# A change to a kernel

A Trainium2 kernel in raw Bass. Each change is traced through the code before it is run; then its result is given, and at the end why.

## The inputs

From the reference program:

~~~python
kernel_name = 'mk_seq_postln_d1_jaxref_r4_1a34f2'
~~~

The reference program's inputs, by name, type and shape:

~~~text
L0_attn_x: float32 [4, 1024, 256]
L0_attn_Wq: float32 [256, 256]
L0_attn_Wk: float32 [256, 256]
L0_attn_Wv: float32 [256, 256]
L0_attn_Wo: float32 [256, 256]
L0_ffn_ln_w: float32 [256]
L0_ffn_ln_b: float32 [256]
L0_ffn_router_w: float32 [256, 8]
L0_ffn_gate_w: float32 [8, 256, 512]
L0_ffn_up_w: float32 [8, 256, 512]
L0_ffn_down_w: float32 [8, 512, 256]
L0_ffn_sh_gate: float32 [256, 512]
L0_ffn_sh_up: float32 [256, 512]
L0_ffn_sh_down: float32 [512, 256]
~~~

## The kernel

This version passes the check below. Parts that the changes do not touch are left out, as marked.

~~~python
from contextlib import ExitStack
import itertools
import concourse.bass as bass
from concourse import mybir
import numpy as np
F32 = mybir.dt.float32
BF16 = mybir.dt.bfloat16
I32 = mybir.dt.int32
ALU = mybir.AluOpType
ACT = mybir.ActivationFunctionType
X = mybir.AxisListType.X
P = 128
BATCH, SEQ, D = 4, 1024, 256
HEADS = 16
DK = D // HEADS
TOKENS = BATCH * SEQ
DC = D // P
BLOCK = 512
BT = BLOCK // P
BLOCKS = TOKENS // BLOCK
TILES = TOKENS // P
# ... lines 22 to 24 left out
UNITS = BATCH * GROUPS
# ... lines 26 to 34 left out
EXPERTS = 8
INNER = 512
IC = INNER // P
REGION = TOKENS + P
SLOTS = TILES + EXPERTS - 1
RECORD = D + 16
def wait(eng, semaphore, value):
    if not isinstance(value, int) or value > 0:
        eng.wait_ge(semaphore, value)
def stand(eng, marker):
    eng.sem_inc(marker, 1)
class Bufs:
# ... lines 47 to 50 left out
    def ps(self, name, shape, dtype=F32):
        return self.ctx.enter_context(self.nc.psum_tensor(name, shape, dtype))
    def sem(self, name):
        return self.ctx.enter_context(self.nc.semaphore(name))
def project(nc, io, keep, scratch):
# ... lines 56 to 58 left out
    with ExitStack() as ctx:
        b = Bufs(nc, ctx)
        w_qk = b.sb("w_qk", [P, 2, DC, D])
        w_v = b.sb("w_v", [P, DC, D])
# ... lines 63 to 68 left out
        qk_ps = b.ps("qk_ps", [P, 2, 2, BLOCK])
        sined_ps = b.ps("sined_ps", [P, 2, BLOCK])
        v_ps = b.ps("v_ps", [P, 2, 2, D])
# ... lines 72 to 80 left out
        dve_stood, pool_stood = b.sem("dve_stood"), b.sem("pool_stood")
# ... lines 82 to 142 left out
        def _(act):
            def high(k):
                act.wait_ge(rot_ready, k + 1)
                wait(act, stored[k % RING], 16 * GROUPS * (k // RING))
                nc.scalar.copy(parts[:, k % RING, 0], rot[:, k % 2]).then_inc(high_ready, 1)
            def mid(k):
                act.wait_ge(rest_ready, k + 1)
                nc.scalar.copy(parts[:, k % RING, 1], rest[:, k % 2]).then_inc(mid_ready, 1)
            def keep_v(k):
# ... lines 152 to 155 left out
                nc.scalar.copy(dst.rearrange("p g t e -> p t g e"),
# ... lines 157 to 212 left out
    both = np.stack([cos * scale, sin * scale, cos, sin], axis=1).astype(np.float32)
# ... lines 214 to 217 left out
class Unit:
# ... lines 219 to 223 left out
    def exists(self):
        return not isinstance(self.i, int) or self.i < UNITS
# ... lines 226 to 256 left out
def attend(nc, io, keep, scratch):
# ... lines 258 to 264 left out
    with ExitStack() as ctx:
# ... lines 266 to 279 left out
        scores_ps = b.ps("scores_ps", [P, 2, 2, BLOCK])
        max_ps = b.ps("max_ps", [P, 2, BLOCK])
        out_ps = b.ps("out_ps", [P, BLOCK])
        turn_ps = b.ps("turn_ps2", [P, BT, P])
# ... lines 284 to 294 left out
        pool_stood = b.sem("pool_stood")
        block = ctx.enter_context(nc.Block())
        @block.sync
        def _(sp):
# ... lines 299 to 314 left out
            def store_heads(u, c):
                if isinstance(u.i, int) and u.i < 0:
# ... lines 317 to 334 left out
        def _(pe):
# ... lines 336 to 373 left out
            def times_v(u, s):
                if isinstance(u.i, int) and u.i < 0:
# ... lines 376 to 390 left out
            def turn_out(u, c):
                if isinstance(u.i, int) and u.i < 0:
# ... lines 393 to 428 left out
        def _(act):
# ... lines 430 to 436 left out
            def copy_out(u, c):
                if isinstance(u.i, int) and u.i < 0:
# ... lines 439 to 441 left out
                nc.scalar.copy(out_t[:, c], out_ps[:]).then_inc(out_copied, 1)
# ... lines 443 to 448 left out
            def load_weights(u):
                if isinstance(u.i, int) or u.slot == 1:
# ... lines 451 to 471 left out
        def _(dve):
# ... lines 473 to 489 left out
            def normalise(u, c):
                if isinstance(u.i, int) and u.i < 0:
# ... lines 492 to 517 left out
        def _(pool):
# ... lines 519 to 526 left out
            def group_v(u):
# ... lines 528 to 530 left out
                stand(pool, pool_stood)
                nc.gpsimd.tensor_copy(v_ones[:, u.slot, :, :, :DK],
                                      v_all[:, u.i].rearrange("p t (h d) -> p t h d", h=GROUP)).then_inc(v_grouped, 1)
            def split_neg(u):
# ... lines 535 to 539 left out
                stand(pool, pool_stood)
# ... lines 541 to 544 left out
                stand(pool, pool_stood)
# ... lines 546 to 548 left out
            def drop_later_keys(u, s):
                c, mt, n0 = steps[s]
                pool.wait_ge(exp_done, 2 * (STEPS * u.i + s) + 2)
                stand(pool, pool_stood)
# ... lines 553 to 567 left out
def by_batch(eng, step):
    step(0)
    with eng.Fori(1, BATCH - 1) as batch:
        step(batch)
    step(BATCH - 1)
def feed(nc, io, keep, scratch, out):
    ident, wo_t, gate_w, up_w, down_w = keep["ident"], keep["wo_t"], keep["gate"], keep["up"], keep["down"]
    ROW_RING, SUM_RING, CONSTS = 3, 3, 14
    with ExitStack() as ctx:
# ... lines 577 to 579 left out
        sh_down = b.sb("sh_down_sb", [P, IC, D])
        router = b.sb("router_sb", [P, DC, EXPERTS])
        ln_w = b.sb("ln_w_sb", [P, D])
        ln_b = b.sb("ln_b_sb", [P, D])
        res = b.sb("res", [P, 2, BT, D])
        heads = b.sb("heads_in", [P, 2, BT, GROUPS, GD])
        heads_t = b.sb("heads_t", [P, DC, BLOCK])
        x1 = b.sb("x1", [P, 2, BT, D])
        xf = b.sb("xf", [P, BT, D])
        xf_t = b.sb("xf_t", [P, 2, DC, BLOCK])
        row = b.sb("row", [P, 2, BT, RECORD])
        total = b.sb("total", [P, 2, BT, D])
        silu = b.sb("silu", [P, 2, INNER])
        hidden = b.sb("hidden", [P, 2, INNER])
        hidden_t = b.sb("hidden_t", [P, 2, INNER])
# ... lines 595 to 603 left out
        number = b.sb("number", [P, BT, EXPERTS])
        number_i = b.sb("number_i", [P, BT, EXPERTS], I32)
        first = b.sb("first", [P, BT])
        chosen = b.sb("chosen", [P, BT, EXPERTS])
        chosen_bf = b.sb("chosen_bf", [P, BT + 1, EXPERTS], BF16)
        rank = b.sb("rank", [P, BT, EXPERTS])
        place = b.sb("place", [P, BT])
        place_i = b.sb("place_i", [P, 2, BT], I32)
        rank_now = b.sb("rank_now", [P, BT])
        counts = b.sb("counts", [P, EXPERTS])
        before = b.sb("before", [P, P], BF16)
        ones = b.sb("ones", [P, P], BF16)
        token_i = b.sb("token_i", [P, BT], I32)
        token = b.sb("token", [P, 2, BT])
        tail_row = b.sb("tail_row", [P, RECORD])
        tail_token_i = b.sb("tail_token_i", [P, 1], I32)
        lane_i = b.sb("lane_i", [P, EXPERTS], I32)
        tail = b.sb("tail", [P, EXPERTS])
        tail_i = b.sb("tail_i", [P, EXPERTS], I32)
        ceil_i = b.sb("ceil_i", [P, EXPERTS], I32)
        tiles = b.sb("tiles", [P, EXPERTS])
        ones_e = b.sb("ones_e", [P, EXPERTS])
        ends = b.sb("ends", [P, EXPERTS])
        starts = b.sb("starts", [P, EXPERTS])
        slot_i = b.sb("slot_i", [P, SLOTS], I32)
        slot = b.sb("slot", [P, SLOTS])
        begun = b.sb("begun", [P, SLOTS, EXPERTS])
        owner = b.sb("owner", [P, SLOTS])
        base = b.sb("base", [P, SLOTS])
        owner_i = b.sb("owner_i", [P, SLOTS], I32)
        source_i = b.sb("source_i", [P, SLOTS], I32)
        rows = b.sb("rows_in", [P, ROW_RING, RECORD])
        sums = b.sb("sums_in", [P, SUM_RING, D])
        rows_t = b.sb("rows_t", [P, 2, D])
        target_i = b.sb("target_i", [P, 2], I32)
        final = b.sb("final", [P, 2, D])
        slot_stats = b.sb("slot_stats", [P, 6])
        slot_moments = b.sb("slot_moments", [P, 2, 2])
        slot_var = b.sb("slot_var", [P, 1])
        slot_rstd = b.sb("slot_rstd", [P, 2])
        front_ps = b.ps("front_ps", [P, DC, BLOCK])
# ... lines 645 to 651 stand in the diff
        const_step, vec_const = b.sem("const_step"), b.sem("vec_const")
        heads_turned, heads_t_kept = b.sem("heads_turned"), b.sem("heads_t_kept")
        wo_done, x1_made, xf_made = b.sem("wo_done"), b.sem("x1_made"), b.sem("xf_made")
        xf_turned, xf_t_kept = b.sem("xf_turned"), b.sem("xf_t_kept")
        routed, chosen_made, ranked, placed = (
            b.sem("routed"), b.sem("chosen_made"), b.sem("ranked"), b.sem("placed"))
        moments_made, rstd_made = b.sem("moments_made"), b.sem("rstd_made")
        pool_step = b.sem("pool_step")
        top_made, tanh_made, score_made, row_made, token_made = (
            b.sem("top_made"), b.sem("tanh_made"), b.sem("score_made"), b.sem("row_made"), b.sem("token_made"))
        rows_scattered = [b.sem("rows_scattered0"), b.sem("rows_scattered1")]
        sums_scattered = [b.sem("sums_scattered0"), b.sem("sums_scattered1")]
        row_tails_set, sum_tails_set = b.sem("row_tails_set"), b.sem("sum_tails_set")
        table_step, tables_made, tail_made = b.sem("table_step"), b.sem("tables_made"), b.sem("tail_made")
        rows_in = [b.sem(f"rows_in{r}") for r in range(ROW_RING)]
        sums_in = [b.sem(f"sums_in{r}") for r in range(SUM_RING)]
        rows_turned, rows_t_kept = b.sem("rows_turned"), b.sem("rows_t_kept")
        targets_made, slot_stats_made, slot_moments_made = (
            b.sem("targets_made"), b.sem("slot_stats_made"), b.sem("slot_moments_made"))
        slot_var_made, slot_rstd_made, final_made = (
            b.sem("slot_var_made"), b.sem("slot_rstd_made"), b.sem("final_made"))
        out_stored = [b.sem("out_stored0"), b.sem("out_stored1")]
        front_step = b.sem("front_step")
        gate_done, up_done, silu_made, hidden_made = (
            b.sem("gate_done"), b.sem("up_done"), b.sem("silu_made"), b.sem("hidden_made"))
        hidden_turned, hidden_t_kept, down_done, added = (
            b.sem("hidden_turned"), b.sem("hidden_t_kept"), b.sem("down_done"), b.sem("added"))
        block = ctx.enter_context(nc.Block())
        x_blocks = io["x"].rearrange("(n t p) d -> n p t d", t=BT, p=P)
        dve_stood, pool_stood = b.sem("dve_stood"), b.sem("pool_stood")
        VEC_STEPS = 16
        @block.sync
        def _(sp):
            def load(i, batch, odd):
                wait(sp, xf_made, i - 1)
                wait(sp, heads_turned, i - 1)
                sp.dma_start(res[:, odd], x_blocks[i]).then_inc(res_in[odd], 16)
                for g in range(GROUPS):
                    sp.dma_start(heads[:, odd, :, g], scratch["heads"][batch * GROUPS + g, odd].rearrange(
                        "p (t e) -> p t e", t=BT)).then_inc(heads_in[odd], 16)
            load(0, 0, 0)
            sp.dma_start(sh_gate[:], io["sh_gate"].rearrange("(c p) n -> p c n", p=P)).then_inc(ffn_in, 16)
            sp.dma_start(sh_up[:], io["sh_up"].rearrange("(c p) n -> p c n", p=P)).then_inc(ffn_in, 16)
            sp.dma_start(sh_down[:], io["sh_down"].rearrange("(c p) n -> p c n", p=P)).then_inc(ffn_in, 16)
            for e in range(EXPERTS):
                sp.dma_start(keep["down"][:, e], io["down_w"][e].rearrange("(c p) n -> p c n", p=P)).then_inc(
                    keep["down_in"], 16)
            def step(batch):
                load(2 * batch + 1, batch, 1)
                if not (isinstance(batch, int) and batch == BATCH - 1):
                    load(2 * batch + 2, batch + 1, 0)
            by_batch(sp, step)
            def load_rows(j):
                if j >= SLOTS:
                    return
                if j >= ROW_RING:
                    sp.wait_ge(rows_turned, j - ROW_RING + 1)
                    sp.wait_ge(targets_made, j - ROW_RING + 1)
                start = sp.value_load(source_i[0:1, j:j + 1], min_val=0, max_val=EXPERTS * REGION - P)
                sp.dma_start(rows[:, j % ROW_RING], scratch["rows"][bass.ds(start, P)]).then_inc(
                    rows_in[j % ROW_RING], 16)
            def load_sums(j):
                if j >= SLOTS:
                    return
                if j >= SUM_RING:
                    sp.wait_ge(added, TILES + j - SUM_RING + 1)
                start = sp.value_load(source_i[0:1, j:j + 1], min_val=0, max_val=EXPERTS * REGION - P)
                sp.dma_start(sums[:, j % SUM_RING], scratch["sums"][bass.ds(start, P)]).then_inc(
                    sums_in[j % SUM_RING], 16)
            sp.wait_ge(tables_made, 1)
            sp.wait_ge(row_tails_set, 16 * EXPERTS)
            for odd in range(2):
                sp.wait_ge(rows_scattered[odd], 16 * BT * BATCH)
            for j in range(ROW_RING):
                load_rows(j)
            sp.wait_ge(sum_tails_set, 16 * EXPERTS)
            for odd in range(2):
                sp.wait_ge(sums_scattered[odd], 16 * BT * BATCH)
# ... lines 730 to 735 left out
        def _(pe):
            def turn_heads(i, batch, odd):
                pe.wait_ge(heads_in[odd], 16 * GROUPS * (batch + 1))
                wait(pe, placed, i)
                for c in range(DC):
                    for t in range(BT):
                        last = nc.tensor.transpose(
                            front_ps[:, c, t * P:(t + 1) * P],
                            heads[:, odd, t, 2 * c:2 * c + 2].rearrange("p g e -> p (g e)"), ident[:])
                last.then_inc(heads_turned, 1)
            def times_wo(i, batch, odd):
                pe.wait_ge(heads_t_kept, i + 1)
                for t in range(BT):
                    for c in range(DC):
                        last = nc.tensor.matmul(front_ps[:, t // 2, t % 2 * D:(t % 2 + 1) * D],
# ... lines 751 to 753 left out
            def turn_xf(i, batch, odd):
                pe.wait_ge(xf_made, i + 1)
                for c in range(DC):
                    for t in range(BT):
                        last = nc.tensor.transpose(front_ps[:, c, t * P:(t + 1) * P],
                                                   xf[:, t, c * P:(c + 1) * P], ident[:])
                last.then_inc(xf_turned, 1)
            def route(i, batch, odd):
                pe.wait_ge(xf_t_kept, i + 1)
                for t in range(BT):
                    for c in range(DC):
                        last = nc.tensor.matmul(front_ps[:, 0, t * EXPERTS:(t + 1) * EXPERTS],
                                                xf_t[:, odd, c, t * P:(t + 1) * P], router[:, c],
                                                start=(c == 0), stop=(c == DC - 1))
                last.then_inc(routed, 1)
            def count_ranks(i, batch, odd):
                pe.wait_ge(chosen_made, i + 1)
                out = front_ps[:, 1, :(BT + 1) * EXPERTS].rearrange("p (t e) -> p t e", e=EXPERTS)
                nc.tensor.matmul(out, before[:], chosen_bf[:], start=True, stop=False)
                for t in range(BT):
                    last = nc.tensor.matmul(out[:, t + 1:], ones[:], chosen_bf[:, t].unsqueeze(1).to_broadcast(
                        [P, BT - t, EXPERTS]), start=False, stop=(t == BT - 1))
                last.then_inc(ranked, 1)
            def gate(i, t, odd):
                pe.wait_ge(xf_t_kept, i + 1)
                wait(pe, silu_made, BT * i + t - 1)
                for c in range(DC):
                    last = nc.tensor.matmul(gate_ps[:, t % 2], xf_t[:, odd, c, t * P:(t + 1) * P], sh_gate[:, c],
                                            start=(c == 0), stop=(c == DC - 1))
                last.then_inc(gate_done, 1)
            def up(i, t, odd):
                wait(pe, hidden_made, BT * i + t - 1)
                for c in range(DC):
                    last = nc.tensor.matmul(up_ps[:, t % 2], xf_t[:, odd, c, t * P:(t + 1) * P], sh_up[:, c],
                                            start=(c == 0), stop=(c == DC - 1))
                last.then_inc(up_done, 1)
            def turn_hidden(i, t):
                pe.wait_ge(hidden_made, BT * i + t + 1)
                wait(pe, hidden_t_kept, BT * i + t)
                for c in range(IC):
                    last = nc.tensor.transpose(hidden_ps[:, c * P:(c + 1) * P],
                                               hidden[:, t % 2, c * P:(c + 1) * P], ident[:])
# ... lines 796 to 804 stand in the diff
                for part in (turn_heads, times_wo, turn_xf, route, count_ranks):
                    part(n, batch, odd)
            def turn_rows(j):
                if j >= SLOTS:
                    return
                pe.wait_ge(rows_in[j % ROW_RING], 16 * (j // ROW_RING + 1))
                if j < 2:
                    pe.wait_ge(placed, BLOCKS)
                else:
                    pe.wait_ge(rows_t_kept, j - 1)
                for c in range(DC):
                    last = nc.tensor.transpose(front_ps[:, j % 2, c * P:(c + 1) * P],
                                               rows[:, j % ROW_RING, c * P:(c + 1) * P], ident[:])
                last.then_inc(rows_turned, 1)
            def expert_gate(j):
                if j >= SLOTS:
                    return
                e = pe.value_load(owner_i[0:1, j:j + 1], min_val=0, max_val=EXPERTS - 1)
                pe.wait_ge(rows_t_kept, j + 1)
                pe.wait_ge(silu_made, TILES + j - 1)
                for c in range(DC):
                    last = nc.tensor.matmul(gate_ps[:, j % 2], rows_t[:, j % 2, c * P:(c + 1) * P], gate_w[:, e, c],
                                            start=(c == 0), stop=(c == DC - 1))
                last.then_inc(gate_done, 1)
            def expert_up(j):
                if j >= SLOTS:
                    return
                e = pe.value_load(owner_i[0:1, j:j + 1], min_val=0, max_val=EXPERTS - 1)
                pe.wait_ge(hidden_made, TILES + j - 1)
                for c in range(DC):
                    last = nc.tensor.matmul(up_ps[:, j % 2], rows_t[:, j % 2, c * P:(c + 1) * P], up_w[:, e, c],
                                            start=(c == 0), stop=(c == DC - 1))
                last.then_inc(up_done, 1)
# ... lines 838 to 846 stand in the diff
                def front(part):
                    if nxt is not None:
                        part(i + 1, nxt, 1 - odd)
                gate(i, 0, odd)
                up(i, 0, odd)
                front(turn_heads)
                gate(i, 1, odd)
                turn_hidden(i, 0)
                up(i, 1, odd)
                front(times_wo)
                down(i, 0)
                gate(i, 2, odd)
                turn_hidden(i, 1)
                up(i, 2, odd)
                down(i, 1)
                gate(i, 3, odd)
                turn_hidden(i, 2)
                up(i, 3, odd)
                if nxt is None:
                    pe.wait_ge(tables_made, 1)
                    pe.wait_ge(keep["weights_in"], 16 * 2 * EXPERTS)
                    pe.wait_ge(keep["down_in"], 16 * EXPERTS)
                    turn_rows(0)
                    turn_rows(1)
                front(turn_xf)
                down(i, 2)
                if nxt is None:
                    expert_gate(0)
                turn_hidden(i, 3)
                if nxt is None:
                    expert_up(0)
                front(route)
                down(i, 3)
                front(count_ranks)
            def step(batch):
                block_step(2 * batch, 0, batch)
                last = isinstance(batch, int) and batch == BATCH - 1
                block_step(2 * batch + 1, 1, None if last else batch + 1)
            pe.wait_ge(const_step, CONSTS)
            pe.wait_ge(small_in, 16 * 3)
            front_alone(0, 0, 0)
            pe.wait_ge(ffn_in, 48)
            by_batch(pe, step)
            for j in range(SLOTS):
                expert_gate(j + 1)
                turn_hidden(BLOCKS, j)
                expert_up(j + 1)
                turn_rows(j + 2)
                expert_down(j)
        @block.scalar
        def _(act):
            act.dma_start(router[:], io["router_w"].rearrange("(c p) n -> p c n", p=P)).then_inc(small_in, 16)
            act.dma_start(ln_w[:], io["ln_w"].partition_broadcast(P)).then_inc(small_in, 16)
            act.dma_start(ln_b[:], io["ln_b"].partition_broadcast(P)).then_inc(small_in, 16)
            def keep_heads(i, batch, odd):
                act.wait_ge(heads_turned, i + 1)
                wait(act, wo_done, i)
                nc.scalar.copy(heads_t[:], front_ps[:]).then_inc(heads_t_kept, 1)
            def keep_xf(i, batch, odd):
                act.wait_ge(xf_turned, i + 1)
                wait(act, up_done, BT * (i - 1))
                nc.scalar.copy(xf_t[:, odd], front_ps[:]).then_inc(xf_t_kept, 1)
            def scale_rows(i, batch, odd):
                act.wait_ge(top_made, i + 1)
                nc.scalar.activation(score[:, 0], top[:], ACT.Tanh, scale=0.5).then_inc(tanh_made, 1)
                act.wait_ge(score_made, i + 1)
                wait(act, rows_scattered[odd], 16 * BT * batch)
                for t in range(BT):
                    last = nc.scalar.activation(row[:, odd, t, :D], xf[:, t], ACT.Copy, scale=score[:, 1, t:t + 1])
                last.then_inc(row_made, 1)
            def make_silu(i, t):
                act.wait_ge(gate_done, BT * i + t + 1)
                wait(act, hidden_made, BT * i + t - 1)
                nc.scalar.activation(silu[:, t % 2], gate_ps[:, t % 2], ACT.Silu).then_inc(silu_made, 1)
            def keep_hidden(i, t):
                act.wait_ge(hidden_turned, BT * i + t + 1)
                wait(act, down_done, BT * i + t - 1)
                nc.scalar.copy(hidden_t[:, t % 2], hidden_ps[:]).then_inc(hidden_t_kept, 1)
            def keep_rows(j):
                if j >= SLOTS:
                    return
                act.wait_ge(rows_turned, j + 1)
                if j >= 2:
                    act.wait_ge(up_done, TILES + j - 1)
                nc.scalar.copy(rows_t[:, j % 2], front_ps[:, j % 2, :D]).then_inc(rows_t_kept, 1)
            def block_step(i, odd, nxt):
                def front(part):
                    if nxt is not None:
                        part(i + 1, nxt, 1 - odd)
                make_silu(i, 0)
                front(keep_heads)
                make_silu(i, 1)
                keep_hidden(i, 0)
                make_silu(i, 2)
                keep_hidden(i, 1)
                make_silu(i, 3)
                keep_hidden(i, 2)
                if nxt is None:
                    keep_rows(0)
                    keep_rows(1)
                    make_silu(BLOCKS, 0)
                front(keep_xf)
                keep_hidden(i, 3)
                front(scale_rows)
            def step(batch):
                block_step(2 * batch, 0, batch)
                last = isinstance(batch, int) and batch == BATCH - 1
                block_step(2 * batch + 1, 1, None if last else batch + 1)
            keep_heads(0, 0, 0)
            keep_xf(0, 0, 0)
            scale_rows(0, 0, 0)
            by_batch(act, step)
            for j in range(SLOTS):
                if j + 1 < SLOTS:
                    make_silu(BLOCKS, j + 1)
                keep_hidden(BLOCKS, j)
                keep_rows(j + 2)
        @block.vector
        def _(dve):
            state = {"n": 0}
            def link(i, instruction):
                state["n"] += 1
                instruction.then_inc(front_step, 1)
                dve.wait_ge(front_step, VEC_STEPS * i + state["n"])
            def take_moments(i, source):
                for t in range(BT):
                    last = nc.vector.bn_stats(stats[:, t], source[:, t])
                link(i, last)
                stand(dve, dve_stood)
# ... lines 976 to 978 left out
            def add_heads(i, batch, odd):
# ... lines 980 to 982 left out
                link(i, nc.vector.tensor_tensor(
                    res[:, odd].rearrange("p t d -> p (t d)"), front_ps[:].rearrange("p c n -> p (c n)"),
# ... lines 985 to 987 left out
            def norm_first(i, batch, odd):
                dve.wait_ge(rstd_made, 2 * i + 1)
                wait(dve, added, BT * (i - 1))
                for t in range(BT):
                    last = nc.vector.tensor_scalar(x1[:, odd, t], res[:, odd, t], moments[:, t, 0:1],
                                                   rstd[:, t:t + 1], ALU.subtract, ALU.mult)
                link(i, last)
                take_moments(i, x1[:, odd])
            def norm_second(i, batch, odd):
                dve.wait_ge(rstd_made, 2 * i + 2)
                wait(dve, row_made, i)
                for t in range(BT):
                    last = nc.vector.scalar_tensor_tensor(xf[:, t], x1[:, odd, t], moments[:, t, 0:1], ln_w[:],
# ... lines 1001 to 1006 left out
            def choose(i, batch, odd):
                dve.wait_ge(routed, i + 1)
                wait(dve, tanh_made, i)
                logits = front_ps[:, 0, :BT * EXPERTS].rearrange("p (t e) -> p t e", e=EXPERTS)
                wide = [P, BT, EXPERTS]
                nc.vector.tensor_reduce(top[:], logits, X, ALU.max).then_inc(top_made, 1)
                dve.wait_ge(top_made, i + 1)
                link(i, nc.vector.tensor_tensor(is_top[:], logits, top[:].unsqueeze(2).to_broadcast(wide), ALU.is_ge))
                link(i, nc.vector.scalar_tensor_tensor(candidate[:], is_top[:], -float(EXPERTS), number[:],
                                                       ALU.mult, ALU.add))
                link(i, nc.vector.tensor_reduce(first[:], candidate[:], X, ALU.min))
                link(i, nc.vector.tensor_scalar(first[:], first[:], float(EXPERTS), None, ALU.add))
                link(i, nc.vector.tensor_tensor(chosen[:], number[:], first[:].unsqueeze(2).to_broadcast(wide),
                                                ALU.is_equal))
                wait(dve, ranked, i)
                nc.vector.tensor_copy(chosen_bf[:, :BT], chosen[:]).then_inc(chosen_made, 1)
                wait(dve, rows_scattered[odd], 16 * BT * batch)
                nc.vector.tensor_copy(row[:, odd, :, D], token[:, odd]).then_inc(token_made, 1)
                dve.wait_ge(tanh_made, i + 1)
                wait(dve, row_made, i)
                nc.vector.tensor_scalar(score[:, 1], score[:, 0], 0.5, 0.5, ALU.mult, ALU.add).then_inc(score_made, 1)
            def find_place(i, batch, odd):
                dve.wait_ge(ranked, i + 1)
                wide = [P, BT, EXPERTS]
                ranks = front_ps[:, 1, :(BT + 1) * EXPERTS].rearrange("p (t e) -> p t e", e=EXPERTS)
                link(i, nc.vector.tensor_tensor(rank[:], ranks[:, :BT],
                                                counts[:].unsqueeze(1).to_broadcast(wide), ALU.add))
                link(i, nc.vector.tensor_tensor(counts[:], counts[:], ranks[:, BT], ALU.add))
                link(i, nc.vector.tensor_tensor(rank[:], rank[:], chosen[:], ALU.mult))
                link(i, nc.vector.tensor_reduce(rank_now[:], rank[:], X, ALU.add))
                link(i, nc.vector.scalar_tensor_tensor(place[:], first[:], float(REGION), rank_now[:],
                                                       ALU.mult, ALU.add))
                wait(dve, rows_scattered[odd], 16 * BT * batch)
                wait(dve, sums_scattered[odd], 16 * BT * batch)
                nc.vector.tensor_copy(place_i[:, odd], place[:]).then_inc(placed, 1)
                dve.wait_ge(token_made, i + 1)
                link(i, nc.vector.tensor_scalar(token[:, odd], token[:, odd], float(2 * BLOCK), None, ALU.add))
                while state["n"] < VEC_STEPS:
                    link(i, nc.vector.tensor_copy(place[:, :1], place[:, 1:2]))
            def times_up(i, t):
                dve.wait_ge(silu_made, BT * i + t + 1)
                dve.wait_ge(up_done, BT * i + t + 1)
                wait(dve, hidden_turned, BT * i + t - 1)
                nc.vector.tensor_tensor(hidden[:, t % 2], silu[:, t % 2], up_ps[:, t % 2],
                                        ALU.mult).then_inc(hidden_made, 1)
            def add_shared(i, t, odd, batch):
# ... lines 1053 to 1059 stand in the diff
                count[0] += 1
                instruction.then_inc(table_step, 1)
                dve.wait_ge(table_step, count[0])
            def make_tables():
                chain(nc.vector.tensor_copy(tail[:], lane_i[:]))
                chain(nc.vector.tensor_tensor(tail[:], tail[:], counts[:], ALU.add))
                nc.vector.tensor_copy(tail_i[:], tail[:]).then_inc(tail_made, 1)
                chain(nc.vector.tensor_scalar(tiles[:], counts[:], float(P - 1), None, ALU.add))
                chain(nc.vector.tensor_copy(ceil_i[:], tiles[:]))
                chain(nc.vector.tensor_scalar(ceil_i[:], ceil_i[:], P.bit_length() - 1, None, ALU.arith_shift_right))
                chain(nc.vector.tensor_copy(tiles[:], ceil_i[:]))
                chain(nc.vector.tensor_tensor_scan(ends[:], ones_e[:], tiles[:], 0.0, ALU.mult, ALU.add))
                chain(nc.vector.tensor_tensor(starts[:], ends[:], tiles[:], ALU.subtract))
                chain(nc.vector.tensor_copy(slot[:], slot_i[:]))
                chain(nc.vector.tensor_scalar(base[:, 0:1], ends[:, EXPERTS - 1:], -1.0, None, ALU.add))
                chain(nc.vector.tensor_scalar(slot[:], slot[:], base[:, 0:1], None, ALU.min))
                wide = [P, SLOTS, EXPERTS]
                starts_wide = starts[:].unsqueeze(1).to_broadcast(wide)
                chain(nc.vector.tensor_tensor(begun[:], starts_wide, slot[:].unsqueeze(2).to_broadcast(wide),
                                              ALU.is_le))
                chain(nc.vector.tensor_reduce(owner[:], begun[:], X, ALU.add))
                chain(nc.vector.tensor_scalar(owner[:], owner[:], -1.0, None, ALU.add))
                chain(nc.vector.tensor_copy(owner_i[:], owner[:]))
                chain(nc.vector.tensor_tensor(begun[:], begun[:], starts_wide, ALU.mult))
                chain(nc.vector.tensor_reduce(base[:], begun[:], X, ALU.max))
                chain(nc.vector.tensor_tensor(base[:], slot[:], base[:], ALU.subtract))
                chain(nc.vector.tensor_scalar(base[:], base[:], float(P), None, ALU.mult))
                chain(nc.vector.scalar_tensor_tensor(base[:], owner[:], float(REGION), base[:], ALU.mult, ALU.add))
                nc.vector.tensor_copy(source_i[:], base[:]).then_inc(tables_made, 1)
            def block_step(i, odd, batch, nxt):
                def front(part):
                    if nxt is not None:
                        part(i + 1, nxt, 1 - odd)
                times_up(i, 0)
                times_up(i, 1)
                front(add_heads)
                add_shared(i, 0, odd, batch)
                front(norm_first)
                times_up(i, 2)
                add_shared(i, 1, odd, batch)
                front(norm_second)
                times_up(i, 3)
                add_shared(i, 2, odd, batch)
                if nxt is None:
                    times_up(BLOCKS, 0)
                front(choose)
                add_shared(i, 3, odd, batch)
                front(find_place)
            def step(batch):
                last = isinstance(batch, int) and batch == BATCH - 1
                block_step(2 * batch, 0, batch, batch)
                if last:
                    make_tables()
                block_step(2 * batch + 1, 1, batch, None if last else batch + 1)
            def add_sum(j):
                dve.wait_ge(down_done, TILES + j + 1)
# ... lines 1116 to 1122 stand in the diff
                dve.wait_ge(added, TILES + j + 1)
                if j >= 1:
                    dve.wait_ge(slot_moments_made, j)
                nc.vector.bn_stats(slot_stats[:], final[:, j % 2]).then_inc(slot_stats_made, 1)
                dve.wait_ge(slot_stats_made, j + 1)
                stand(dve, dve_stood)
                nc.vector.bn_aggr(slot_moments[:, j % 2], slot_stats[:]).then_inc(slot_moments_made, 1)
            def normalise(j):
                dve.wait_ge(slot_rstd_made, j + 1)
                dve.wait_ge(slot_moments_made, j + 1)
                nc.vector.tensor_scalar(final[:, j % 2], final[:, j % 2], slot_moments[:, j % 2, 0:1],
                                        slot_rstd[:, j % 2:j % 2 + 1], ALU.subtract, ALU.mult).then_inc(final_made, 1)
            nc.vector.memset(counts[:], 0.0).then_inc(vec_const, 1)
            nc.vector.memset(chosen_bf[:], 0.0).then_inc(vec_const, 1)
            dve.wait_ge(vec_const, 2)
            dve.wait_ge(const_step, CONSTS)
            dve.wait_ge(small_in, 16 * 3)
            for odd in range(2):
                nc.vector.tensor_scalar(token[:, odd], token_i[:], float(odd * BLOCK), None,
                                        ALU.add).then_inc(vec_const, 1)
            dve.wait_ge(vec_const, 4)
            for part in (add_heads, norm_first, norm_second, choose, find_place):
                part(0, 0, 0)
            by_batch(dve, step)
            for j in range(SLOTS):
                if j + 1 < SLOTS:
                    times_up(BLOCKS, j + 1)
                if j >= 1:
                    normalise(j - 1)
                add_sum(j)
            normalise(SLOTS - 1)
        @block.gpsimd
        def _(pool):
            nc.gpsimd.memset(minus_half[:], -0.5).then_inc(const_step, 1)
            nc.gpsimd.memset(ones[:], 1.0).then_inc(const_step, 1)
            nc.gpsimd.memset(before[:], 1.0).then_inc(const_step, 1)
            nc.gpsimd.iota(number_i[:], pattern=[[0, BT], [1, EXPERTS]], base=0,
                           channel_multiplier=0).then_inc(const_step, 1)
            nc.gpsimd.iota(token_i[:], pattern=[[P, BT]], base=0, channel_multiplier=1).then_inc(const_step, 1)
            nc.gpsimd.iota(tail_token_i[:], pattern=[[0, 1]], base=TOKENS, channel_multiplier=1).then_inc(const_step, 1)
            nc.gpsimd.iota(lane_i[:], pattern=[[REGION, EXPERTS]], base=0, channel_multiplier=1).then_inc(const_step, 1)
            nc.gpsimd.iota(slot_i[:], pattern=[[1, SLOTS]], base=0, channel_multiplier=0).then_inc(const_step, 1)
            nc.gpsimd.memset(ones_e[:], 1.0).then_inc(const_step, 1)
            nc.gpsimd.memset(tail_row[:], 0.0).then_inc(const_step, 1)
            nc.gpsimd.memset(row[:], 0.0).then_inc(const_step, 1)
            pool.wait_ge(const_step, 11)
            nc.gpsimd.tensor_copy(tail_row[:, D:D + 1], tail_token_i[:]).then_inc(const_step, 1)
            nc.gpsimd.tensor_copy(number[:], number_i[:]).then_inc(const_step, 1)
            nc.gpsimd.affine_select(out=before[:], in_=before[:], compare_op=ALU.is_gt, fill=0.0, base=0,
                                    pattern=[[1, P]], channel_multiplier=-1).then_inc(const_step, 1)
            pool.wait_ge(const_step, CONSTS)
            def make_rstd(i, which):
                k = 2 * i + which
                pool.wait_ge(moments_made, k + 1)
                stand(pool, pool_stood)
                nc.gpsimd.tensor_scalar(var_eps[:], moments[:, :, 1], EPS, None, ALU.add).then_inc(pool_step, 1)
                pool.wait_ge(pool_step, k + 1)
                nc.gpsimd.tensor_tensor(rstd[:], var_eps[:], minus_half[:], ALU.pow).then_inc(rstd_made, 1)
            def scatter_rows(i, odd):
                pool.wait_ge(placed, i + 1)
                pool.wait_ge(row_made, i + 1)
                pool.wait_ge(token_made, i + 1)
                stand(pool, pool_stood)
                for t in range(BT):
                    nc.gpsimd.indirect_dma_start(
# ... lines 1188 to 1204 stand in the diff
            def front(i, odd):
                make_rstd(i, 0)
# ... lines 1207 to 1218 stand in the diff
                nc.gpsimd.tensor_scalar(slot_var[:], slot_moments[:, j % 2, 1:2], EPS, None,
                                        ALU.add).then_inc(slot_var_made, 1)
                if j >= 2:
                    pool.wait_ge(final_made, j - 1)
                pool.wait_ge(slot_var_made, j + 1)
                nc.gpsimd.tensor_tensor(slot_rstd[:, j % 2:j % 2 + 1], slot_var[:], minus_half[:, 0:1],
                                        ALU.pow).then_inc(slot_rstd_made, 1)
            def scatter_out(j):
                pool.wait_ge(final_made, j + 1)
                pool.wait_ge(targets_made, j + 1)
                if j >= 1:
                    pool.wait_ge(out_stored[(j - 1) % 2], 16 * ((j - 1) // 2 + 1))
                nc.gpsimd.indirect_dma_start(
                    out, bass.IndirectOffsetOnAxis(target_i[:, j % 2:j % 2 + 1], 0),
                    final[:, j % 2], None).then_inc(out_stored[j % 2], 16)
            front(0, 0)
            by_batch(pool, step)
            for j in range(SLOTS):
                if j >= 1:
                    scatter_out(j - 1)
                make_slot_rstd(j)
            scatter_out(SLOTS - 1)
            pool.wait_ge(out_stored[0], 16 * ((SLOTS + 1) // 2))
            pool.wait_ge(out_stored[1], 16 * (SLOTS // 2))
def layer(nc, io, out):
    scratch = {
        "qk": [nc.dram_tensor(f"{n}_parts", [UNITS, PARTS, GD, SEQ], BF16).ap() for n in "qk"],
        "heads": nc.dram_tensor("heads_rows", [UNITS, 2, P, BT * GD], F32).ap(),
        "rows": nc.dram_tensor("expert_rows", [EXPERTS * REGION, RECORD], F32).ap(),
        "sums": nc.dram_tensor("expert_sums", [EXPERTS * REGION, D], F32).ap(),
    }
    with ExitStack() as ctx:
        b = Bufs(nc, ctx)
        keep = {
            "ident": b.sb("ident", [P, P]),
            "wo_t": b.sb("wo_t", [P, DC, D]),
            "gate": b.sb("gate_sb", [P, EXPERTS, DC, INNER]),
            "up": b.sb("up_sb", [P, EXPERTS, DC, INNER]),
            "weights_in": b.sem("weights_in"),
            "down_in": b.sem("down_in"),
        }
        shared = b.sb("v_then_down", [P, TOKENS * D // P])
# ... lines 1261 to 1265 left out
_INPUTS = {
    "x": "L0_attn_x", "Wq": "L0_attn_Wq", "Wk": "L0_attn_Wk", "Wv": "L0_attn_Wv", "Wo": "L0_attn_Wo",
    "ln_w": "L0_ffn_ln_w", "ln_b": "L0_ffn_ln_b", "router_w": "L0_ffn_router_w", "gate_w": "L0_ffn_gate_w",
    "up_w": "L0_ffn_up_w", "down_w": "L0_ffn_down_w", "sh_gate": "L0_ffn_sh_gate", "sh_up": "L0_ffn_sh_up",
    "sh_down": "L0_ffn_sh_down",
}
def kernel(**inputs):
# ... lines 1273 to 1276 left out
    arrays["x"] = arrays["x"].reshape(TOKENS, D)
# ... lines 1278 to 1287 left out
    out = nc.dram_tensor("out", [TOKENS + P, D], F32, kind="ExternalOutput").ap()
# ... lines 1289 to 1291 left out
~~~

## The check

Each version is built for the chip and then run in the instruction-level simulator with its race detector on. The run must end, and the outputs must be finite and agree with the reference within bounds. A version can fail by a data race, a semaphore race, a deadlock, NaN or inf, wrong values, a read of memory that it has not written, or a refusal by the build. The simulator fills memory that was never written with NaN and refuses most reads of bytes that still belong to an earlier tile.

## Change 1, to the kernel above

~~~diff
--- before.py
+++ after.py
@@ -645,7 +645,7 @@
         gate_ps = b.ps("gate_ps", [P, 2, INNER])
         up_ps = b.ps("up_ps", [P, 2, INNER])
         hidden_ps = b.ps("hidden_ps", [P, INNER])
-        down_ps = b.ps("down_ps", [P, D])
+        down_ps = b.ps("down_ps", [P, 2, D])
         ffn_in, small_in = b.sem("ffn_in"), b.sem("small_in")
         res_in = [b.sem("res_in0"), b.sem("res_in1")]
         heads_in = [b.sem("heads_in0"), b.sem("heads_in1")]
@@ -796,9 +796,9 @@
                 last.then_inc(hidden_turned, 1)
             def down(i, t):
                 pe.wait_ge(hidden_t_kept, BT * i + t + 1)
-                wait(pe, added, BT * i + t)
+                wait(pe, added, BT * i + t - 1)
                 for c in range(IC):
-                    last = nc.tensor.matmul(down_ps[:], hidden_t[:, t % 2, c * P:(c + 1) * P], sh_down[:, c],
+                    last = nc.tensor.matmul(down_ps[:, t % 2], hidden_t[:, t % 2, c * P:(c + 1) * P], sh_down[:, c],
                                             start=(c == 0), stop=(c == IC - 1))
                 last.then_inc(down_done, 1)
             def front_alone(n, batch, odd):
@@ -838,9 +838,9 @@
             def expert_down(j):
                 e = pe.value_load(owner_i[0:1, j:j + 1], min_val=0, max_val=EXPERTS - 1)
                 pe.wait_ge(hidden_t_kept, TILES + j + 1)
-                pe.wait_ge(added, TILES + j)
+                pe.wait_ge(added, TILES + j - 1)
                 for c in range(IC):
-                    last = nc.tensor.matmul(down_ps[:], hidden_t[:, j % 2, c * P:(c + 1) * P], down_w[:, e, c],
+                    last = nc.tensor.matmul(down_ps[:, j % 2], hidden_t[:, j % 2, c * P:(c + 1) * P], down_w[:, e, c],
                                             start=(c == 0), stop=(c == IC - 1))
                 last.then_inc(down_done, 1)
             def block_step(i, odd, nxt):
@@ -1053,7 +1053,7 @@
                 dve.wait_ge(down_done, BT * i + t + 1)
                 if t == 0:
                     wait(dve, sums_scattered[odd], 16 * BT * batch)
-                nc.vector.scalar_tensor_tensor(total[:, odd, t], x1[:, odd, t], 2.0, down_ps[:],
+                nc.vector.scalar_tensor_tensor(total[:, odd, t], x1[:, odd, t], 2.0, down_ps[:, t % 2],
                                                ALU.mult, ALU.add).then_inc(added, 1)
             count = [0]
             def chain(instruction):
@@ -1116,7 +1116,7 @@
                 dve.wait_ge(sums_in[j % SUM_RING], 16 * (j // SUM_RING + 1))
                 if j >= 2:
                     dve.wait_ge(out_stored[j % 2], 16 * (j // 2))
-                nc.vector.tensor_tensor(final[:, j % 2], down_ps[:], sums[:, j % SUM_RING],
+                nc.vector.tensor_tensor(final[:, j % 2], down_ps[:, j % 2], sums[:, j % SUM_RING],
                                         ALU.add).then_inc(added, 1)
                 nc.vector.tensor_copy(target_i[:, j % 2:j % 2 + 1],
                                       rows[:, j % ROW_RING, D:D + 1]).then_inc(targets_made, 1)
@@ -1188,17 +1188,18 @@
                         scratch["rows"], bass.IndirectOffsetOnAxis(place_i[:, odd, t:t + 1], 0),
                         row[:, odd, t], None).then_inc(rows_scattered[odd], 16)
             def scatter_sums(i, odd):
-                pool.wait_ge(added, BT * (i + 1))
-                stand(pool, pool_stood)
                 for t in range(BT):
+                    pool.wait_ge(added, BT * i + t + 1)
+                    stand(pool, pool_stood)
                     nc.gpsimd.indirect_dma_start(
                         scratch["sums"], bass.IndirectOffsetOnAxis(place_i[:, odd, t:t + 1], 0),
                         total[:, odd, t], None).then_inc(sums_scattered[odd], 16)
-            def set_tails():
+            def set_row_tails():
                 pool.wait_ge(tail_made, 1)
                 for e in range(EXPERTS):
                     nc.gpsimd.indirect_dma_start(scratch["rows"], bass.IndirectOffsetOnAxis(tail_i[:, e:e + 1], 0),
                                                  tail_row[:], None).then_inc(row_tails_set, 16)
+            def set_sum_tails():
                 for e in range(EXPERTS):
                     nc.gpsimd.indirect_dma_start(scratch["sums"], bass.IndirectOffsetOnAxis(tail_i[:, e:e + 1], 0),
                                                  tail_row[:, :D], None).then_inc(sum_tails_set, 16)
@@ -1207,12 +1208,15 @@
                 make_rstd(i, 1)
                 scatter_rows(i, odd)
             def step(batch):
+                last = isinstance(batch, int) and batch == BATCH - 1
                 front(2 * batch + 1, 1)
+                if last:
+                    set_row_tails()
                 scatter_sums(2 * batch, 0)
-                if not (isinstance(batch, int) and batch == BATCH - 1):
+                if last:
+                    set_sum_tails()
+                else:
                     front(2 * batch + 2, 0)
-                else:
-                    set_tails()
                 scatter_sums(2 * batch + 1, 1)
             def make_slot_rstd(j):
                 pool.wait_ge(slot_moments_made, j + 1)
~~~

### Trace

1. The diff, hunk by hunk.
 - `down_ps` grows from [P, D] to [P, 2, D] in PSUM.
 - `down` waits for `added` at `BT * i + t - 1` and writes `down_ps[:, t % 2]`.
 - `expert_down` waits for `added` at `TILES + j - 1` and writes `down_ps[:, j % 2]`.
 - `add_shared` reads `down_ps[:, t % 2]`.
 - `add_sum` reads `down_ps[:, j % 2]`.
 - `scatter_sums` moves its `added` wait and its `stand` into the loop over t, and `set_tails` is split into `set_row_tails` and `set_sum_tails`.
 - `step` on Pool calls the two halves around `scatter_sums(2 * batch, 0)` in the last batch.

2. PSUM space. Per partition, `front_ps` is 2 × 512 × 4 = 4096 bytes, which is 2 banks. `gate_ps` is 2 banks, `up_ps` 2 banks and `hidden_ps` 1 bank. `down_ps` was 1024 bytes and is now 2 × 256 × 4 = 2048 bytes. The sum is 16384 bytes, exactly 8 banks. It fits, and one matmul output of 256 fp32 stays inside one bank. With the other buffers all whole banks, the 2048 bytes of `down_ps` are the remaining bank. Both halves, `down_ps[:, 0]` and `down_ps[:, 1]`, therefore lie in the same bank on all four quadrants. The other doubled buffers here, `gate_ps` and `up_ps`, spend a full bank on each half.

3. Do the accumulation bits survive? The matmul at c == 0 with `start=True` clears the written bits of the whole bank, the other half's included. PE finishes all four matmuls of one group before it starts the next, and the finished half is only read afterwards. The data stays. The Trainium skill's PSUM page says that only bits are cleared. Values do not suffer from this.

4. Is a half overwritten before it is read? `down(i, t)` writes half t % 2, last used at t - 2, and waits for `added` ≥ 4i + t - 1, which counts the addition of t - 2. For i = 0, t = 2 the wait is 1, so `add_shared(0, 0)` has finished. For i = 0, t = 0 and t = 1 the values are -1 and 0, and `wait` skips them. For i = 1, t = 0 the wait is 3 and half 0 was last read by t = 2, the third addition. For expert j = 0 the wait is 31, and tile 30 is the last even reader. Addressing by half closes.

5. What about two engines in the bank at once? Take i = 0, t = 1. Before the change `down(0, 1)` waited for `added` ≥ 1, so `add_shared(0, 0)` had read the bank. Now the value is 0 and the wait vanishes. Does another chain supply the order? PE issues `down(i, 0)`, `gate(i, 2, odd)`, `turn_hidden(i, 1)`, `up(i, 2, odd)`, `down(i, 1)`.

6. The waits on that stretch after `down(0, 0)`, for i = 0: `gate` needs `xf_t_kept` ≥ 1 and `silu_made` ≥ 1, `turn_hidden(0, 1)` needs `hidden_made` ≥ 2 and `hidden_t_kept` ≥ 1, `up(0, 2)` needs `hidden_made` ≥ 1, and `down(0, 1)` needs `hidden_t_kept` ≥ 2. On DVE the order is `times_up(i, 0)`, `times_up(i, 1)`, `front(add_heads)`, `add_shared(i, 0, ...)`. So `hidden_made` reaches 2 before `add_shared(0, 0)` is even issued. ACT's `keep_hidden(0, 1)` needs `hidden_turned` ≥ 2 and `down_done` ≥ 0, neither of which comes after the addition. No chain passes through `added` 1.

7. Hence `down(0, 1)` writes `down_ps[:, 1]` while `add_shared(0, 0)`, released by `down_done` ≥ 1, may read `down_ps[:, 0]`. TensorE writes and VectorE reads one bank in the same quadrants, with nothing between them. The PSUM page of the Trainium skill states that this collides even at disjoint columns, raises `PSUM_COLLISION` and can return wrong data. Disjoint halves are no defence.

8. Other trips. For t = 2 with a following block, `front(turn_xf)` comes before `down(i, 2)` and waits for `xf_made`, made by `norm_second` after `add_shared(i, 1)`; that pair is ordered. For t = 3, `turn_hidden(i, 3)` needs `times_up(i, 3)`, which stands before `add_shared(i, 2)` on DVE. `front(route)` needs `xf_t_kept`, which also does not follow that addition. The pair is open again. For t = 0 of the next block, `hidden_made` of that block follows `add_shared(i, 3)` on DVE, whose queue the PSUM page calls strict FIFO, so it closes.

9. Expert trips, j = 5: `expert_down(5)` waits for `added` ≥ 36, the addition of slot 3. It also needs `hidden_made` of slot 5. DVE's loop runs `times_up(BLOCKS, 5)` in its trip 4, ahead of `normalise(3)` and `add_sum(4)`. So `add_sum(4)` reads half 0 while `expert_down(5)` writes half 1. The same bank overlap recurs in this loop.

10. `scatter_sums`: does `total[:, odd, t]` exist when sent? `added` ≥ 4i + t + 1 counts exactly additions through t of block i, all by DVE. `place_i` was already awaited through `placed` in `scatter_rows`. The reuse waits on `sums_scattered` in `add_shared` and `find_place` still count four increments per block. Both parities close.

11. Could the tails hang? In the last batch, `set_row_tails` waits for `tail_made`, set in `make_tables` after DVE's block 6. Block 6 needs `sums_scattered[0]` ≥ 192, from blocks 0, 2 and 4, and its front part for block 7 needs `sums_scattered[1]` ≥ 192, from blocks 1, 3 and 5. All were issued earlier on Pool. `make_rstd(7, ...)` is in `front`, before the wait. No cycle. The row tails still increment `row_tails_set` eight times by 16, and the sum tails likewise.

12. Weighing. Addressing, counts, space and Pool order hold. The fault is the shortened `added` wait over two halves of one bank: an unordered PE write and DVE read, first at `down(0, 1)` against `add_shared(0, 0)`, again at t = 3 and in the expert loop. A detector that tracks banks is forecast to report a PSUM bank conflict. The remaining doubt is whether it works by bytes alone or by actual overlap in time.

Verdict before the run: it fails with a data race (chance of passing: 12 in 100).

### Result

The version failed with a data race.

~~~text
PsumBankConflict: PSUM bank conflict (core 0): PE WRITE(down_ps) and the earlier DVE READ(down_ps) both use PSUM bank 7, partitions 0-31, and nothing orders them: the earlier instruction is DVE instruction #829 and engine PE is only synchronized with DVE instructions through #819.
Prior Instruction I-12340 : DVE TensorScalarPtr wait:S[down_done]>=1 out=[dt.float32@total_set:[[2048, 128], [1, 256]]] in=[dt.float32@x1_set:[[2048, 128], [1, 256]], 2, dt.float32@down_ps_set:[[512, 128], [1, 256]]] op0=AluOpType.mult reverse0=False op1=AluOpType.add reverse1=False apply_transpose=False is_tensor_scalar_addr=False is_scalar_tensor_tensor=True is_tensor_tensor_scan=False negate_second_output=False  update:S[added]++1
Current Instruction I-7135 :  PE Matmult wait:S[hidden_t_kept]>=2 out=[dt.float32@down_ps_set+256:[[512, 128], [1, 256]]] in=[dt.float32@sh_down_sb_set:[[1024, 128], [1, 256]], dt.float32@hidden_t_set+512:[[1024, 128], [1, 128]]] start_tensor_calc=True stop_tensor_calc=False tile_size=(128, 128) tile_position=(0, 0) 
~~~

## Why change 1 failed

Another version passed the same check. Against the failing version (the hunks that bear on the fault; one other is left out):

~~~diff
--- before.py
+++ after.py
@@ -645,7 +645,7 @@
         gate_ps = b.ps("gate_ps", [P, 2, INNER])
         up_ps = b.ps("up_ps", [P, 2, INNER])
         hidden_ps = b.ps("hidden_ps", [P, INNER])
-        down_ps = b.ps("down_ps", [P, 2, D])
+        down_ps = b.ps("down_ps", [P, D])
         ffn_in, small_in = b.sem("ffn_in"), b.sem("small_in")
         res_in = [b.sem("res_in0"), b.sem("res_in1")]
         heads_in = [b.sem("heads_in0"), b.sem("heads_in1")]
@@ -680,6 +680,8 @@
         x_blocks = io["x"].rearrange("(n t p) d -> n p t d", t=BT, p=P)
         dve_stood, pool_stood = b.sem("dve_stood"), b.sem("pool_stood")
         VEC_STEPS = 16
+        def slot_down(j):
+            return front_ps[:, 1, :D] if j % 2 else down_ps[:]
         @block.sync
         def _(sp):
             def load(i, batch, odd):
@@ -796,9 +798,9 @@
                 last.then_inc(hidden_turned, 1)
             def down(i, t):
                 pe.wait_ge(hidden_t_kept, BT * i + t + 1)
-                wait(pe, added, BT * i + t - 1)
+                wait(pe, added, BT * i + t)
                 for c in range(IC):
-                    last = nc.tensor.matmul(down_ps[:, t % 2], hidden_t[:, t % 2, c * P:(c + 1) * P], sh_down[:, c],
+                    last = nc.tensor.matmul(down_ps[:], hidden_t[:, t % 2, c * P:(c + 1) * P], sh_down[:, c],
                                             start=(c == 0), stop=(c == IC - 1))
                 last.then_inc(down_done, 1)
             def front_alone(n, batch, odd):
@@ -808,12 +810,12 @@
                 if j >= SLOTS:
                     return
                 pe.wait_ge(rows_in[j % ROW_RING], 16 * (j // ROW_RING + 1))
-                if j < 2:
+                if j == 0:
                     pe.wait_ge(placed, BLOCKS)
                 else:
-                    pe.wait_ge(rows_t_kept, j - 1)
+                    pe.wait_ge(rows_t_kept, j)
                 for c in range(DC):
-                    last = nc.tensor.transpose(front_ps[:, j % 2, c * P:(c + 1) * P],
+                    last = nc.tensor.transpose(front_ps[:, 0, c * P:(c + 1) * P],
                                                rows[:, j % ROW_RING, c * P:(c + 1) * P], ident[:])
                 last.then_inc(rows_turned, 1)
             def expert_gate(j):
@@ -838,9 +840,10 @@
             def expert_down(j):
                 e = pe.value_load(owner_i[0:1, j:j + 1], min_val=0, max_val=EXPERTS - 1)
                 pe.wait_ge(hidden_t_kept, TILES + j + 1)
-                pe.wait_ge(added, TILES + j - 1)
+                if j != 1:
+                    pe.wait_ge(added, TILES + max(j - 1, 0))
                 for c in range(IC):
-                    last = nc.tensor.matmul(down_ps[:, j % 2], hidden_t[:, j % 2, c * P:(c + 1) * P], down_w[:, e, c],
+                    last = nc.tensor.matmul(slot_down(j), hidden_t[:, j % 2, c * P:(c + 1) * P], down_w[:, e, c],
                                             start=(c == 0), stop=(c == IC - 1))
                 last.then_inc(down_done, 1)
             def block_step(i, odd, nxt):
@@ -928,7 +931,7 @@
                 act.wait_ge(rows_turned, j + 1)
                 if j >= 2:
                     act.wait_ge(up_done, TILES + j - 1)
-                nc.scalar.copy(rows_t[:, j % 2], front_ps[:, j % 2, :D]).then_inc(rows_t_kept, 1)
+                nc.scalar.copy(rows_t[:, j % 2], front_ps[:, 0, :D]).then_inc(rows_t_kept, 1)
             def block_step(i, odd, nxt):
                 def front(part):
                     if nxt is not None:
@@ -1053,7 +1056,7 @@
                 dve.wait_ge(down_done, BT * i + t + 1)
                 if t == 0:
                     wait(dve, sums_scattered[odd], 16 * BT * batch)
-                nc.vector.scalar_tensor_tensor(total[:, odd, t], x1[:, odd, t], 2.0, down_ps[:, t % 2],
+                nc.vector.scalar_tensor_tensor(total[:, odd, t], x1[:, odd, t], 2.0, down_ps[:],
                                                ALU.mult, ALU.add).then_inc(added, 1)
             count = [0]
             def chain(instruction):
@@ -1116,7 +1119,7 @@
                 dve.wait_ge(sums_in[j % SUM_RING], 16 * (j // SUM_RING + 1))
                 if j >= 2:
                     dve.wait_ge(out_stored[j % 2], 16 * (j // 2))
-                nc.vector.tensor_tensor(final[:, j % 2], down_ps[:, j % 2], sums[:, j % SUM_RING],
+                nc.vector.tensor_tensor(final[:, j % 2], slot_down(j), sums[:, j % SUM_RING],
                                         ALU.add).then_inc(added, 1)
                 nc.vector.tensor_copy(target_i[:, j % 2:j % 2 + 1],
                                       rows[:, j % ROW_RING, D:D + 1]).then_inc(targets_made, 1)
~~~

The change makes `down_ps` `[P, 2, D]`: 2 × 256 × 4 = 2048 bytes, so both halves lie in one bank, which the message calls bank 7. It also lowers PE's wait in `down` from `BT * i + t` to `BT * i + t - 1`. At i = 0, t = 1 the value is 0 and `wait` emits nothing; the message shows the matmul waiting only for `hidden_t_kept` ≥ 2. The earlier DVE read takes `down_ps` at offset 0, waits for `down_done` ≥ 1 and increments `added`, which fits `add_shared(0, 0, ...)`. PE writes at `+256`. PE is synchronized with DVE only through #819; the read is #829. Disjoint halves do not help: the deciding rule, from the message and the skill's PSUM page, is that two engines need an order per bank and quadrant.

In the repair, `down_ps = b.ps("down_ps", [P, D])` and `wait(pe, added, BT * i + t)` restore the order for the shared tiles. For expert slots `slot_down` alternates `down_ps` with `front_ps[:, 1, :D]`, a different bank, and row transposes move to `front_ps[:, 0]`. This cures the conflict.

A chip would be exposed too: the PSUM page has TensorE writes colliding with VectorE reads at disjoint columns, with error status 1004 and wrong read data, if the accesses overlap in time. This version was not run on a chip.

The trace in hindsight. The forecast was right. Steps 5 to 7 decided it: the vanished wait at `down(0, 1)`, no other chain to `add_shared(0, 0)`, one shared bank. The message names that pair and settles step 12's doubt whether the detector "works by bytes alone": it reports a bank conflict at disjoint offsets without needing observed overlap. Step 9 is false for its pair at j = 5. Before `expert_down(5)` PE issues `turn_rows(7)`, which waits for `rows_in[1]` ≥ 48. SP's `load_rows(7)` supplies the last 16 only after `targets_made` ≥ 5, and `add_sum(4)` raises that count after its read of `down_ps`, so the two accesses are ordered. The step overlooked this chain. It is missing for j = 37 and j = 38, where `turn_rows(j + 2)` returns at once because SLOTS is 39, so the pair stays open in those two last trips. The run did not reach the expert loop; in the passing version neighbouring slots use `down_ps` and `front_ps[:, 1, :D]`, which lie in different banks. Step 8's t = 3 conflict is likewise removed by the restored wait. No printed hunk of the repair touches the Pool rearrangement of steps 10 and 11, but one hunk is left out, so their closure rests on the trace's own count.

To carry over. When a PSUM buffer is doubled and its reuse wait is loosened by one, check that each half occupies its own bank; two halves in one bank and quadrant still need PE's write and the other engine's read of the neighbouring half ordered.
